# A change to a kernel

A Trainium2 kernel in raw Bass. Each change is traced through the code before it is run; then its result is given, and at the end why.

## The inputs

From the reference program:

~~~python
kernel_name = 'mk_conv_seq_d2_conv_nchw96_r2_7472c2'
~~~

The reference program's inputs, by name, type and shape:

~~~text
x: float32 [8, 48, 96, 96]
L0_conv_w_f: float32 [192, 96, 3, 3]
L0_conv_b_f: float32 [192]
L0_conv_w_b: float32 [192, 96, 3, 3]
L0_conv_b_b: float32 [192]
L0_conv_w_proj: float32 [48, 96]
L0_conv_gamma: float32 [48]
L0_conv_beta: float32 [48]
L1_conv_w_pw1: float32 [288, 48]
L1_conv_bn1_g: float32 [288]
L1_conv_bn1_b: float32 [288]
L1_conv_bn1_m: float32 [288]
L1_conv_bn1_v: float32 [288]
L1_conv_w_dw: float32 [288, 1, 3, 3]
L1_conv_bnd_g: float32 [288]
L1_conv_bnd_b: float32 [288]
L1_conv_bnd_m: float32 [288]
L1_conv_bnd_v: float32 [288]
L1_conv_w_pw2: float32 [48, 288]
L1_conv_bn2_g: float32 [48]
L1_conv_bn2_b: float32 [48]
L1_conv_bn2_m: float32 [48]
L1_conv_bn2_v: float32 [48]
L1_conv_w_mask: float32 [1, 48]
L1_conv_b_mask: float32 [1]
L1_conv_w_sal: float32 [288, 48]
L1_conv_b_sal: float32 [288]
~~~

## The kernel

This version passes the check below. Parts that the changes do not touch are left out, as marked.

~~~python
from contextlib import ExitStack
import numpy as np
import concourse.bass as bass
from concourse import mybir
F32 = mybir.dt.float32
F32R = mybir.dt.float32r
I32 = mybir.dt.int32
BF16 = mybir.dt.bfloat16
ACT = mybir.ActivationFunctionType
ALU = mybir.AluOpType
AX = mybir.AxisListType
B, C, H, W = 8, 48, 96, 96
HB = B // 2
HC = 48
HID = 288
P = 128
LO, HI = 0, 64
# ... lines 18 to 20 left out
HG = 96
NG = HID // HG
TOPK = 144
EPS = 1e-5
S1, T1, TAP, SD, TD, W2, NPAR = 0, 1, 2, 11, 12, 13, 64
UNITS = 3
UC = 64
# ... lines 28 to 32 left out
KEPT = 3
KEPT_PX = 2 * B * W
CONSTS = 3 * P + HG + 2 * UNITS * UC
ROW_B = B
P_IMAGES = (0, 4, 1, 5, 2, 6)
D_UNITS = (ROW_B, 3, 7)
D_IMAGES = D_UNITS[1:]
GROUPS = (0, 1, 3, 2)
W_A = 0
W_B = W_A + HB * P
W_DG = W_B + HB * 32
W_P2 = W_DG + len(P_IMAGES) * 9 * 32
FOLDED = 2 + 64
W_D2 = W_P2 + len(P_IMAGES) * 2 * FOLDED
W_B2 = W_D2 + len(D_IMAGES) * 64
W_PRM = W_B2 + 2 * P
W_PRB = W_PRM + 13 * (B + 1)
W_ZT = W_PRB + 4
WCOLS = W_ZT + 1
H1_PX = (CH + 2) * WP
SHARED = max(2 * KEPT * KEPT_PX, WCOLS + 5 * H1_PX + CPX)
def carved(shared, at, *shape):
# ... lines 55 to 57 left out
    flat = shared[:, at:at + size]
# ... lines 59 to 63 left out
def at_least(eng, sem, value):
    if not isinstance(value, int) or value > 0:
        eng.wait_ge(sem, value)
def recurrence(nc, x_steps, w_gates, w_kinds, h_rows, x_lanes, x_parts, x_copied, h_kept, w_proj, wp, wp_loaded):
    STEPS = H
    SETS = 8
    FULL = B * WP
    XC = 16
    XR = C - XC
    KEEP = 40.0
    with ExitStack() as ctx:
        def sb(name, shape, dt=F32):
            return ctx.enter_context(nc.sbuf_tensor(name, shape, dt))
        def sem(name):
            return ctx.enter_context(nc.semaphore(name))
# ... lines 79 to 84 left out
        state = [sb(f"state{e}", [P, 2, B, WP], F32R) for e in range(2)]
        x_both = [sb(f"x_both{e}", [P, B, WP], F32R) for e in range(2)]
        x_taps = [sb(f"x_taps{e}", [P, B, WP], F32R) for e in range(2)]
        x_last = [sb(f"x_last{e}", [P, B, WP], F32R) for e in range(2)]
        x_raw = [sb(f"x_raw{e}", [P, B, W]) for e in range(2)]
# ... lines 90 to 92 left out
        sig_o = [sb(f"sig_o{e}", [P, B, W]) for e in range(2)]
        h_new = [sb(f"h_new{e}", [P, B, W]) for e in range(2)]
# ... lines 95 to 141 left out
        def _(sp):
            def load_raw(t, e):
                for d in range(2):
                    a = x_steps[t, HI * d + XC:HI * d + C]
                    twice = bass.AP(tensor=a.tensor, offset=a.offset, ap=[[B * W, XR], [0, 2], [1, B * W]])
# ... lines 147 to 150 left out
            def shift(e):
                high = [x_both[e][HI * d:HI * d + HI:2].bitcast(F32).rearrange("p b w -> p (b w)") for d in range(2)]
                for d, a in enumerate(high):
                    own = x_taps[e][HI * d:HI * d + HI].bitcast(F32).rearrange("p b w -> p (b w)")[:, 0:FULL - 2]
                    two = bass.AP(tensor=a.tensor, offset=a.offset, ap=[a.ap[0], [1, 2], [1, FULL - 2]])
                    sp.dma_start(own, two).then_inc(taps_in[e], 16)
                for d, a in enumerate(high):
                    own = x_last[e][HI * d:HI * d + XR].bitcast(F32).rearrange("p b w -> p (b w)")
                    sp.dma_start(own, a).then_inc(last_in[e], 16)
            def store_h(i, e):
                for d in range(2):
                    two = i if d == 0 else i * -1 + (H // 2 - 1)
                    own = slice(HI * d, HI * d + HI)
                    row = e if d == 0 else 1 - e
                    if isinstance(two, int) and not KEPT <= two < H // 2 - KEPT:
                        to = h_kept[own, two if two < KEPT else two - H // 2 + 2 * KEPT, row]
                    else:
                        to = h_rows[two, own, row]
                    sp.dma_start(to, h_new[e][own]).then_inc(h_stored[e], 16)
# ... lines 170 to 214 left out
        def _(pe):
            pe.wait_ge(w_high_ready, 2)
            pe.wait_ge(ones_ready, 2)
            def product(p, d, m, w, n, moving, start=False, stop=False):
                own = slice(HI * d, HI * d + HI)
                return nc.tensor.matmul(gates[p][d][:, m, 0:NH], w[own, n, m, :], moving[own], start=start, stop=stop)
            def body(i, first, last):
                for e in range(2):
                    for p in range(2):
# ... lines 224 to 227 left out
                        at_least(pe, so_ready, q - 1)
# ... lines 229 to 260 left out
        def _(act):
# ... lines 262 to 264 left out
            nc.scalar.activation(w_part[:, 0, 0:1], state[0][:, 0, 0, 0:1].bitcast(F32), ACT.Copy)
            for d in range(2):
                act.wait_ge(w_loaded[d], 176)
            for part in (slice(4, 8), slice(0, 4)):
                nc.scalar.activation(w_high[:, part], w_raw[:, part], ACT.Copy).then_inc(w_high_ready, 1)
# ... lines 270 to 292 left out
        def _(dve):
# ... lines 294 to 302 left out
            def cast_x(u, e, loaded):
                dve.wait_ge(raw_in[e], loaded)
                nc.vector.tensor_copy(x_both[e][:, :, 1:1 + W], x_raw[e][:]).then_inc(x_cast, 1)
            def finish_x(u, e):
                dve.wait_ge(x_cast, u + 1)
                nc.vector.scalar_tensor_tensor(x_both[e][:, :, 1:1 + W], x_both[e][:, :, 1:1 + W].bitcast(F32), minus[:, 0:1],
                                               x_raw[e][:], ALU.mult, ALU.add).then_inc(x_ready, 1)
# ... lines 310 to 323 left out
            nc.vector.tensor_scalar(w_part[:], w_high[:, 7].bitcast(F32), kinds[:, 1:2], None, ALU.mult).then_inc(w_part_ready, 1)
            nc.vector.tensor_tensor(w_low[:, 4:7], w_raw[:, 4:7], w_high[:, 4:7].bitcast(F32), ALU.subtract).then_inc(w_low_ready, 1)
            dve.wait_ge(w_part_ready, 1)
            nc.vector.scalar_tensor_tensor(w_low[:, 7], w_raw[:, 7], kinds[:, 0:1], w_part[:], ALU.mult, ALU.add).then_inc(w_low_ready, 1)
# ... lines 328 to 333 left out
            def body(i, first, last):
                for e in range(2):
                    for p in range(2):
# ... lines 337 to 343 left out
                        nc.vector.tensor_tensor(f_c[p][:], sig_f[p][:], cell[p][:], ALU.mult).then_inc(fc_ready, 1)
# ... lines 345 to 347 left out
                        nc.vector.tensor_tensor(i_g[p][:], sig_i[p][:], tanh_g[p][:], ALU.mult).then_inc(ig_ready, 1)
                        dve.wait_ge(fc_ready, q + 1)
                        dve.wait_ge(ig_ready, q + 1)
                        nc.vector.tensor_tensor(cell[p][:], f_c[p][:], i_g[p][:], ALU.add).then_inc(cell_ready, 1)
                        dve.wait_ge(tc_ready, q + 1)
                        dve.wait_ge(so_ready, q + 1)
                        if p == 0:
                            if not (last and e == 1):
                                dve.wait_ge(next_in[e], 32 * (i + 1))
                            at_least(dve, h_stored[e], 32 * i)
                        nc.vector.tensor_tensor(h_new[e][:, halves(p)], sig_o[e][:, halves(p)], tanh_c[p][:],
                                                ALU.mult).then_inc(h_ready, 1)
# ... lines 360 to 364 left out
        def _(pool):
# ... lines 366 to 391 left out
            zeros = bass.AP(tensor=none.tensor, offset=none.offset, ap=[[0, 2], [1, 16 * B * W]])
# ... lines 393 to 400 left out
def projection(nc, h_rows, h_kept, wp, wp_loaded, y, stats):
    ROWS, BUFS = 2, 4
# ... lines 403 to 406 left out
    with ExitStack() as ctx:
        def sem(name):
            return ctx.enter_context(nc.semaphore(name))
        h_in = [ctx.enter_context(nc.sbuf_tensor(f"h_in{n}", [P, ROWS, B, W], F32)) for n in range(BUFS)]
# ... lines 411 to 414 left out
        def pair_at(i, n):
            if isinstance(i, int) and BUFS * i + n < HERE:
                place = BUFS * i + n
                return place if place < KEPT else place - HERE + H // 2
# ... lines 419 to 439 left out
        def _(pe):
            pe.wait_ge(wp_loaded, 16)
            def body(i):
                for k in range(TURN):
# ... lines 444 to 450 left out
                    at_least(pe, row_kept, TURN * (i - 1) + k + 1)
# ... lines 452 to 463 left out
                                         ps[:, k, 0:NH].rearrange("p (b r w) -> p b r w", b=HB, r=1),
                                         ACT.Identity).then_inc(row_kept, 1)
            turns(act, body)
        @block.vector
        def _(dve):
            def body(i):
                for k in range(TURN):
                    dve.wait_ge(row_kept, TURN * i + k + 1)
                    nc.vector.bn_stats(stats[:, bass.ds(row_at(i, k) * 6, 6)],
                                       y[:, :, bass.ds(row_at(i, k), 1), :]).then_inc(row_measured, 1)
# ... lines 474 to 480 stand in the diff
    BLOCK = 512
    BLOCKS = PX // BLOCK
    with ExitStack() as ctx:
        def sb(name, shape, dt=F32):
            return ctx.enter_context(nc.sbuf_tensor(name, shape, dt))
        def sem(name):
            return ctx.enter_context(nc.semaphore(name))
        pairing = sb("pairing", [P, P])
        nv = sb("nv", [P, 4, 8])
        half_stat = sb("half_stat", [P, 2])
# ... lines 491 to 496 left out
        x_in = [carved(shared, n * PART, PART) for n in range(BUFS)]
# ... lines 498 to 505 left out
        ident, ones = cst[:, P:2 * P], cst[:, 2 * P:3 * P]
        before = cst[:, 3 * P:3 * P + HG]
        sal = sb("sal", [HG, NG, B])
        spread = [sb(f"spread{n}", [HG, NG, HG]) for n in range(2)]
        above = sb("above", [HG, NG, B])
        chosen = sb("chosen", [HG, NG, B])
        scratch = sb("scratch", [HG, NG, HID])
        most = sb("most", [HG, 1])
        scales = sb("scales", [C, C])
        ps_s = ctx.enter_context(nc.psum_tensor("ps_s", [P, NG, B], F32))
        ps_b = [ctx.enter_context(nc.psum_tensor(f"ps_b{n}", [P, 512], F32)) for n in range(2)]
        ps_p = ctx.enter_context(nc.psum_tensor("ps_p", [P, NG, B], F32))
# ... lines 518 to 524 stand in the diff
        d, t = [0], [0]
        marks = {}
        def load(sp, i):
            sp.dma_start(x_in[i % BUFS][:], x_parts[i]).then_inc(x_loaded[i % BUFS], 16)
        def own(i):
            return y[:, i % HB].rearrange("p r w -> p (r w)")[:, i // HB * PART:(i // HB + 1) * PART]
        @block.sync
        def _(sp):
            sp.dma_start(pairing[:], consts[:, 0:P]).then_inc(pairing_loaded, 16)
            sp.dma_start(nv[:], norms).then_inc(nv_loaded, 16)
            sp.wait_ge(x_copied, 16 * 4 * PARTS)
# ... lines 536 to 549 left out
            for pair in range(HB):
                sp.dma_start(mask_rows[:, pair].rearrange("h (j x) -> j h x", x=BLOCK),
                             masks[32 * pair:32 * pair + BLOCKS]).then_inc(masks_stored, 16)
        @block.vector
        def _(dve):
# ... lines 555 to 561 left out
            then(nc.vector.scalar_tensor_tensor(moments[:, 1:2], half_stat[:, 0:1], half_stat[:, 0:1],
                                                half_stat[:, 1:2], ALU.mult, ALU.add))
# ... lines 564 to 568 left out
            nc.vector.tensor_scalar(ratio[:, 0:1], half_stat[:, 0:1], half_stat[:, 0:1], -1.0, ALU.mult,
                                    ALU.mult).then_inc(side_step, 1)
            dve.wait_ge(side_step, 2)
            then(nc.vector.tensor_tensor(nv[:, 0, 7:8], ratio[:, 0:1], half_stat[:, 1:2], ALU.add))
            then(nc.vector.tensor_scalar(tmp[:], nv[:, 0, :], EPS, None, ALU.add))
            dve.wait_ge(rooted, 1)
            then(nc.vector.reciprocal(ratio[:], root[:]))
            then(nc.vector.tensor_tensor(ratio[:], ratio[:], tmp[:], ALU.mult))
            then(nc.vector.tensor_tensor(ratio[:], ratio[:], root[:], ALU.add))
            then(nc.vector.tensor_scalar(root[:], ratio[:], 0.5, None, ALU.mult))
            then(nc.vector.reciprocal(ratio[:], root[:]))
            then(nc.vector.tensor_tensor(folded[:, 0, :], ratio[:], nv[:, 1, :], ALU.mult))
            nc.vector.tensor_tensor(tmp[:], folded[:, 0, :], nv[:, 3, :], ALU.mult).then_inc(side_step, 1)
            dve.wait_ge(side_step, 3)
            then(nc.vector.tensor_tensor(folded[:, 1, :], nv[:, 2, :], tmp[:], ALU.subtract))
            dve.wait_ge(mask_loaded, 48)
            nc.vector.tensor_scalar(limit[:, 1:2], limit[:, 0:1], -1.0, None, ALU.mult).then_inc(limit_ready, 1)
            for i in range(PARTS):
                dve.wait_ge(relued, i + 1)
                dve.wait_ge(x_loaded[i % BUFS], 16 * (i // BUFS) + 16)
                at = own(i)
                nc.vector.scalar_tensor_tensor(at, at, 1.0, x_in[i % BUFS][:], ALU.mult, ALU.add,
                                               accum_out=part_sums[:, i:i + 1]).then_inc(added, 1)
            dve.wait_ge(added, PARTS)
            nc.vector.tensor_reduce(sums[:], part_sums[:].rearrange("p (n b) -> p b n", b=HB), AX.X, ALU.add).then_inc(sums_ready, 1)
            def do(ins, wait=True):
                d[0] += 1
                ins.then_inc(dve_did, 1)
                if wait:
                    dve.wait_ge(dve_did, d[0])
            dve.wait_ge(loaded, 80)
            nc.vector.tensor_scalar(scales[:], ident[0:C, 0:C], folded[0:C, 0, 6:7], None, ALU.mult).then_inc(scales_ready, 1)
            for g in range(NG):
# ... lines 602 to 616 stand in the diff
                for g in range(NG):
                    do(nc.vector.tensor_scalar(scratch[:, g, :], ps_b[b % 2][0:HG, 0:HID], sal[:, g, b:b + 1], 0.0,
                                               ALU.is_gt, ALU.add, accum_out=above[:, g, b:b + 1]), False)
                marks["counted", b] = d[0]
            dve.wait_ge(dve_did, d[0])
            do(nc.vector.tensor_scalar(chosen[:], above[:], float(TOPK), None, ALU.is_lt))
            marks["chosen"] = d[0]
# ... lines 624 to 629 stand in the diff
            do(nc.vector.tensor_reduce(most[:], ps_t[0:HG], AX.X, ALU.max))
            dve.wait_ge(scales_spread, 1)
            for g in range(NG):
                nc.vector.tensor_tensor(par[:, g, W2:W2 + C], par[:, g, W2:W2 + C], ps_z[0:HG], ALU.mult).then_inc(w2_scaled, 1)
            dve.wait_ge(w2_scaled, NG)
            do(nc.vector.tensor_scalar(passes[0:1, 0:1], most[0:1], float(TOPK), 1.0, ALU.is_gt, ALU.add))
        @block.scalar
        def _(act):
            act.wait_ge(step, 6)
            nc.scalar.activation(root[:], tmp[:], ACT.Sqrt).then_inc(rooted, 1)
            act.wait_ge(step, 13)
            for i in range(PARTS):
                at = own(i)
                nc.scalar.activation(at, at, ACT.Relu, bias=folded[:, 1, 7:8],
                                     scale=folded[:, 0, 7:8]).then_inc(relued, 1)
            act.wait_ge(pe_did, 1)
# ... lines 646 to 651 stand in the diff
            pe.wait_ge(step, 3)
            nc.tensor.matmul(ps, pairing[:], moments[:], start=True, stop=True).then_inc(averaged, 1)
            pe.wait_ge(mask_loaded, 48)
            def block_of(j, pairs):
                for pair in pairs:
                    for half in range(2):
                        lanes = slice(64 * half, 64 * half + 64)
                        mm = nc.tensor.matmul(logits[32 * pair:32 * pair + 32, half, :], w_one[lanes, 31 - j:63 - j],
                                              y[lanes, pair].rearrange("p r w -> p (r w)")[:, BLOCK * j:BLOCK * (j + 1)],
                                              start=(j == 0), stop=(j == BLOCKS - 1), skip_group_check=True)
# ... lines 662 to 670 left out
            def did(mm, name):
                mm.then_inc(pe_did, 1)
                t[0] += 1
                assert t[0] == marks_pe(*name), name
            pe.wait_ge(loaded, 80)
            pe.wait_ge(sums_ready, 1)
            for g in range(NG):
                for half in range(2):
                    mm = nc.tensor.matmul(ps_s[0:HG, g, HB * half:HB * half + HB], ws[:, half, g, :], sums[:],
                                          start=(g == 0 and half == 0), stop=(g == NG - 1 and half == 1),
                                          skip_group_check=True)
            did(mm, ("sal", 0))
# ... lines 683 to 689 stand in the diff
                    ("spread", b))
                if b < 3:
                    block_of(BLOCKS - 3 + b, (2, 3))
            pe.wait_ge(dve_did, marks["chosen"])
            first = True
            for g in range(NG):
                for k in range(g + 1):
                    nc.tensor.matmul(ps_p[0:HG, g, :], (before if k == g else ones)[0:HG, 0:HG], chosen[:, k, :],
                                     start=first, stop=(g == NG - 1 and k == g), skip_group_check=True)
                    first = False
            for g in range(NG):
                mm = nc.tensor.matmul(ps_t[0:HG, :], ones[0:HG, 0:HG], chosen[:, g, :], start=(g == 0), stop=(g == NG - 1))
            did(mm, ("places", 0))
        @block.gpsimd
        def _(pool):
            nc.gpsimd.memset(w_one[:], 0.0).then_inc(one_clear, 1)
def marks_pe(what, n):
    if what == "sal":
        return 1
    if what == "spread":
# ... lines 710 to 716 stand in the diff
        def sb(name, shape, dt=F32):
# ... lines 718 to 729 stand in the diff
        ps_tail = ctx.enter_context(nc.psum_tensor("ps_tail", [P, 512], F32))
# ... lines 731 to 738 stand in the diff
            return bass.AP(tensor=ap.tensor, offset=ap.offset, ap=[ap.ap[0], [0, count]] + list(ap.ap[1:]))
        @block.sync
        def _(sp):
            n = sp.value_load(passes[0:1, 0:1], min_val=1, max_val=2)
            with sp.If(n > 1):
                sp.wait_ge(cleared, 2)
# ... lines 745 to 750 stand in the diff
        def _(pool):
            def program(q):
                nc.gpsimd.memset(tile(q)[:, W_B:W_B + HB * 32], 0.0)
                nc.gpsimd.memset(tile(q)[:, W_P2:W_PRM], 0.0).then_inc(cleared, 1)
            program(0)
            n = pool.value_load(passes[0:1, 0:1], min_val=1, max_val=2)
            with pool.If(n > 1):
                program(1)
        @block.tensor
        def _(pe):
            def program(q):
                for k, b in enumerate(ORDER):
                    pair, half = b % HB, b // HB
                    if half == 0:
                        pe.wait_ge(onehot_ready, (B + 1) * q + k + 2)
                        at_least(pe, w1_copied, HB * q + pair - 1)
                        for g in range(NG):
                            for h in range(2):
                                mm = nc.tensor.matmul(ps_w[pair % 2][64 * h:64 * h + 64, 0:TOPK], w1[:, g, :],
# ... lines 770 to 783 stand in the diff
                                                  par[:, g, :], start=(g == 0), stop=(g == NG - 1), skip_group_check=True)
                    mm.then_inc(gathered, 1)
                at_least(pe, last_copied, q)
                pe.wait_ge(onehot_ready, (B + 1) * (q + 1))
                for turn in range(2):
                    for g in range(NG):
                        for i in range(HB):
                            lane = 32 * ((i + 2 * turn) % HB)
                            mm = nc.tensor.matmul(ps_tail[lane:lane + 32, NPAR * turn:NPAR * (turn + 1)],
                                                  onehot_b[:, g, i, :, :], par[:, g, :],
                                                  start=(g == 0), stop=(g == NG - 1), skip_group_check=True)
                mm.then_inc(tail_gathered, 1)
            n = pe.value_load(passes[0:1, 0:1], min_val=1, max_val=2)
            program(0)
            with pe.If(n > 1):
                program(1)
        @block.scalar
        def _(act):
            def program(q):
                act.wait_ge(cleared, q + 1)
                for pair in range(HB):
                    act.wait_ge(w1_gathered, HB * q + pair + 1)
                    got = ps_w[pair % 2]
                    nc.scalar.activation(tile(q)[:, W_A + P * pair:W_A + P * (pair + 1)], got[:, 0:P], ACT.Copy)
                    for half in range(2):
# ... lines 809 to 830 stand in the diff
                    one.then_inc(onehot_ready, 1)
                dve.wait_ge(onehot_ready, (B + 1) * q + B)
                for g in range(NG):
                    one = nc.vector.tensor_copy(onehot_b[:, g].rearrange("p i h k -> p h i k"),
                                                onehot[:, g, :, P:TOPK].rearrange("p (h i) k -> p h i k", h=2))
                one.then_inc(onehot_ready, 1)
                dve.wait_ge(cleared, q + 1)
                for k, b in enumerate(ORDER):
                    dve.wait_ge(gathered, B * q + k + 1)
                    got = ps_q[k % 2]
# ... lines 841 to 855 stand in the diff
                        taps = bass.AP(tensor=col.tensor, offset=col.offset, ap=list(col.ap) + [[0, 32]])
                        to = W_DG + 32 * 9 * u
                        nc.vector.tensor_tensor(w[:, to:to + 32 * 9].rearrange("p (t k) -> p t k", t=9),
                                                repeated(ident32[:], 9), taps, ALU.mult).then_inc(diagonal, 1)
                    else:
                        u = D_IMAGES.index(b)
                        nc.vector.tensor_copy(w[:, W_D2 + 64 * u:W_D2 + 64 * u + C], got[:, W2:W2 + C]).then_inc(copied_out, 1)
                dve.wait_ge(tail_gathered, q + 1)
                nc.vector.tensor_copy(w[:, W_PRM + 13 * B:W_PRM + 13 * B + 13], ps_tail[:, 0:W2])
                for turn in range(2):
                    for half in range(2):
                        to = W_B2 + P * turn + 64 * half
                        nc.vector.tensor_scalar(w[:, to:to + C], ps_tail[:, NPAR * turn + W2:NPAR * turn + W2 + C],
                                                half_of[:, half:half + 1], None, ALU.mult)
                for x in range(2):
                    for h in range(2):
                        own = slice(64 * h, 64 * h + 64)
                        turn = x ^ h
                        nc.vector.tensor_copy(w[own, W_PRB + 2 * x:W_PRB + 2 * x + 2],
                                              ps_tail[own, NPAR * turn + SD:NPAR * turn + TD + 1])
                if q == 0:
                    nc.vector.tensor_copy(w[:, W_ZT:W_ZT + 1], folded[:, 1, 6:7]).then_inc(last_copied, 1)
                else:
                    nc.vector.memset(w[:, W_ZT:W_ZT + 1], 0.0).then_inc(last_copied, 1)
            program(0)
            n = dve.value_load(passes[0:1, 0:1], min_val=1, max_val=2)
            with dve.If(n > 1):
                program(1)
def bottleneck(nc, shared, y, out_lanes, packs, passes, mask_rows, masks_stored):
    NP, ND, NZ = len(P_IMAGES) // 2, len(D_UNITS), len(GROUPS)
    JOBS = 9
    with ExitStack() as ctx:
        def sb(name, shape, dt=F32):
            return ctx.enter_context(nc.sbuf_tensor(name, shape, dt))
        def sem(name):
            return ctx.enter_context(nc.semaphore(name))
        mask = sb("mask", [P, CPX], BF16)
        wt = carved(shared, 0, WCOLS)
        h1 = [carved(shared, WCOLS + H1_PX * n, CH + 2, WP) for n in range(5)] + [sb("h1_5", [P, CH + 2, WP])]
        h1p, h1d = h1[0:4], h1[4:6]
        acc = [sb(f"acc{n}", [P, CPX]) for n in range(ND)]
        h2p = [carved(shared, WCOLS + 5 * H1_PX, 2, NH)] + [sb(f"h2p{n}", [P, 2, NH]) for n in (1, 2)]
# ... lines 898 to 913 left out
        def par(unit, col):
# ... lines 915 to 940 left out
        def pair_of(b, c):
            return NP * c + P_IMAGES.index(b) // 2
        def h1_of(b, c):
            if b in P_IMAGES:
                return h1p[P_IMAGES.index(b) % 2 + 2 * (pair_of(b, c) % 2)]
            return h1d[(ND * c + D_UNITS.index(b)) % 2]
        def over_passes(eng, one_pass):
            one_pass(0)
            n = eng.value_load(passes[0:1, 0:1], min_val=1, max_val=2)
# ... lines 950 to 953 left out
        def _(sp):
# ... lines 955 to 972 left out
            npass = sp.value_load(passes[0:1, 0:1], min_val=1, max_val=2)
            with sp.If(npass > 1):
                sp.wait_ge(out_added, 16 * (ALL_Z - 1))
                sp.wait_ge(late_added, 16)
                sp.dma_start(wt[:], packs).then_inc(w_in, 16)
# ... lines 978 to 980 left out
        def _(pe):
            def one_pass(o):
                J, D, PU, Z = ALL_JOBS * o, ALL_D * o, ALL_P * o, ALL_Z * o
                def begin(j, bank):
                    if j not in (1, 2):
                        at_least(pe, relu1_done, 2 * (J + j) + bank)
                def pw1(c, pair, r):
                    j = job(c, pair, r)
                    lo, hi, _ = span(c, r)
                    for half in range(2):
                        own = slice(64 * half, 64 * half + 64)
                        begin(j, half)
                        mm = nc.tensor.matmul(bank_of(j, half)[:, 0:(hi - lo) * W], wt[own, W_A + P * pair:W_A + P * (pair + 1)],
                                              y[own, pair, lo:hi, :], start=True, stop=True)
                    mm.then_inc(pw1_done, 1)
                def pw1_b(c):
                    for r in range(2):
                        lo, hi, _ = span(c, r)
                        begin(job_b(c), r)
                        for pair in range(HB):
                            mm = nc.tensor.matmul(bank_of(job_b(c), r)[32 * pair:32 * pair + 32, 0:(hi - lo) * W],
                                                  wt[:, W_B + 32 * pair:W_B + 32 * (pair + 1)],
                                                  y[:, pair, lo:hi, :], start=True, stop=True)
                    mm.then_inc(pw1_done, 1)
                def taps(c, k, these):
# ... lines 1006 to 1009 left out
                    for tap in these:
                        dy, dx = divmod(tap, 3)
                        for m in range(2):
                            for x in range(2):
                                to = W_DG + 32 * (9 * (2 * k + x) + tap)
                                for i in range(2):
                                    for b in range(2):
                                        own = slice(64 * i + 32 * b, 64 * i + 32 * b + 32)
                                        lane = 64 * m + 32 * (b ^ x)
                                        mm = nc.tensor.matmul(psd[lane:lane + 32, 2 * x + i, 0:NH], wt[own, to:to + 32],
                                                              h1p[2 * (s % 2) + x][own, dy + 4 * m:dy + 4 * m + 4, dx:dx + W],
                                                              start=(tap == 0), stop=(tap == 8), skip_group_check=True)
                    if these[-1] == 8:
                        mm.then_inc(taps_done, 1)
                def pw2(c, g):
                    n, pair = group(c, g), GROUPS[g]
# ... lines 1026 to 1030 left out
                    if pair < NP:
                        s = NP * c + pair
                        pe.wait_ge(relu2p_done, 2 * (PU + s) + 3)
                        for i in range(2):
                            for half in range(2):
                                for m in range(2):
                                    own = slice(64 * m, 64 * m + 64)
                                    to = W_P2 + FOLDED * (2 * (2 * pair + half) + i) + 2
                                    mm = nc.tensor.matmul(to_sums[64 * half:64 * half + 64, m, 0:NH], wt[own, to:to + 64],
                                                          h2p[(2 * s + half) % 3][own, i, :], start=(i == 0), stop=False,
                                                          skip_group_check=True)
                        mm.then_inc(h2p_read, 1)
                    else:
                        pe.wait_ge(relu2_done, D + ND * c + D_UNITS.index(pair + HB) + 2)
                        for m in range(2):
                            for half in range(2):
                                d = D_UNITS.index(pair + HB * half)
                                to = W_D2 + 64 * D_IMAGES.index(pair + HB * half)
                                nc.tensor.matmul(to_sums[64 * half:64 * half + 64, m, 0:NH], wt[:, to:to + 64],
                                                 acc[d][:, m * NH:(m + 1) * NH], start=True, stop=False,
                                                 skip_group_check=True)
                    if pair < NP:
                        pe.wait_ge(relu2_done, D + ND * c + 2)
                    for m in range(2):
                        lane = 32 * ((pair + 2 * m) % HB)
                        mm = nc.tensor.matmul(to_sums[:, m, 0:NH], wt[lane:lane + 32, W_B2 + P * m:W_B2 + P * (m + 1)],
                                              h2b[lane:lane + 32, m, :], start=False, stop=True, skip_group_check=True)
# ... lines 1058 to 1101 left out
        def _(act):
# ... lines 1103 to 1107 left out
            def one_pass(o):
                J, D, PU, Z = ALL_JOBS * o, ALL_D * o, ALL_P * o, ALL_Z * o
                none = bass.AP(tensor=zero[:].tensor, offset=zero[:].offset, ap=[zero[:].ap[0], [0, W]])
                def clear_edge(h1, c, r):
                    if c == 0 and r == 0:
                        nc.scalar.activation(h1[:, 0, 1:1 + W], none, ACT.Copy)
                    if c == NCH - 1 and r == 1:
                        nc.scalar.activation(h1[:, CH + 1, 1:1 + W], none, ACT.Copy)
                def free(b, c):
                    if b in P_IMAGES:
# ... lines 1118 to 1122 left out
                def keep(b, c, r, bank):
# ... lines 1124 to 1126 left out
                    return nc.scalar.activation(h1[:, first:first + hi - lo, 1:1 + W],
                                                bank[:, 0:(hi - lo) * W].rearrange("p (r w) -> p r w", w=W), ACT.Relu,
                                                bias=par(b, T1), scale=par(b, S1))
                def relu1(c, pair, r):
                    j = job(c, pair, r)
                    act.wait_ge(pw1_done, J + j + 2)
                    for half in range(2):
                        b = pair + HB * half
# ... lines 1135 to 1142 left out
                def product(c, s, j):
# ... lines 1144 to 1149 left out
                    nc.scalar.activation(rows(acc[s][:]), window(h1d[d % 2], 0), ACT.Copy,
                                         scale=par(D_UNITS[s], TAP)).then_inc(prod_done, 1)
                def relu2(c, s):
# ... lines 1153 to 1155 left out
                    if s:
                        b = D_UNITS[s]
                        nc.scalar.activation(a[:], a[:], ACT.Relu, bias=par(b, TD), scale=par(b, SD)).then_inc(relu2_done, 1)
# ... lines 1159 to 1161 left out
                    nc.scalar.activation(h2b[:, 0, :], a[:, 0:NH], ACT.Relu, bias=par(ROW_B, TD), scale=par(ROW_B, SD))
                    for x in range(2):
                        own, to = slice(64 * x, 64 * x + 64), slice(64 * (1 - x), 64 * (1 - x) + 64)
                        col = W_PRB + 2 * x
                        last = nc.scalar.activation(h2b[to, 1, :], a[own, NH:2 * NH], ACT.Relu, bias=wt[own, col + 1:col + 2],
                                                    scale=wt[own, col:col + 1])
                    last.then_inc(relu2_done, 1)
                def relu2p(c, k, x):
# ... lines 1170 to 1172 left out
                    at_least(act, h2p_read, PU + s - 1 + x)
                    for i in range(2):
                        col = W_P2 + FOLDED * (2 * (2 * k + x) + i)
                        last = nc.scalar.activation(h2p[(2 * s + x) % 3][:, i, :], psd[:, 2 * x + i, 0:NH], ACT.Relu,
                                                    bias=wt[:, col + 1:col + 2], scale=wt[:, col:col + 1])
# ... lines 1178 to 1216 left out
        def _(dve):
            dve.sem_inc(acc_done, 1)
            dve.sem_inc(zm_done, 1)
            def one_pass(o):
                D, Z = ALL_D * o, ALL_Z * o
                TAPS = 8
                def add_taps(c, s, these):
# ... lines 1224 to 1226 left out
                    for tap in these:
# ... lines 1228 to 1230 left out
                        nc.vector.scalar_tensor_tensor(a, window(h1d[d % 2], tap), par(D_UNITS[s], TAP + tap), a, ALU.mult,
                                                       ALU.add).then_inc(acc_done if tap == TAPS else chain, 1)
                def masked(c, g):
# ... lines 1234 to 1236 left out
                    if n != LATE:
                        at_least(dve, out_added, 16 * ((ALL_Z - 1) * o + n - (n == LAST)))
                    zm, m = (v[:].rearrange("p (m n) -> p m n", m=2) for v in (z_late if n == LATE else z, mask))
                    nc.vector.scalar_tensor_tensor(zm, sums_of(n)[:, :, 0:NH], wt[:, W_ZT:W_ZT + 1], m, ALU.add,
                                                   ALU.mult).then_inc(zm_done, 1)
# ... lines 1242 to 1261 left out
        def _(pool):
            pool.wait_ge(masks_stored, 16 * HB)
# ... lines 1264 to 1267 left out
            def one_pass(o):
                Z = ALL_Z * o
                for n in range(ALL_Z):
# ... lines 1271 to 1276 left out
                    pool.dma_start(out_lanes[:, at:at + CPX], (z_late if late else z)[0:HI + C],
                                   accum_op=ALU.add).then_inc(late_added if late else out_added, 16)
# ... lines 1279 to 1281 left out
def build(nc, x_steps, x_lanes, w_gates, w_kinds, w_proj, norms, consts, w_sal, b_sal, hid, w_pw1, w_mask, b_mask, out):
    h_rows = nc.dram_tensor("h_rows", [H // 2, P, 2, B, W], F32).ap()
    packs = nc.dram_tensor("packs", [P, WCOLS], F32).ap()
    mask_rows = nc.dram_tensor("mask_rows", [2, HB, PX], BF16).ap()
    x_parts = nc.dram_tensor("x_parts", [X_PARTS, P, X1_PART], F32).ap()
    with ExitStack() as ctx:
        def sb(name, shape, dt=F32):
            return ctx.enter_context(nc.sbuf_tensor(name, shape, dt))
        x_copied, wp_loaded = (ctx.enter_context(nc.semaphore(name)) for name in ("x_copied", "wp_loaded"))
        shared = sb("shared", [P, SHARED])
        wp = sb("wp", [P, 64])
        h_kept = carved(shared, 0, 2 * KEPT, 2, B, W)
        recurrence(nc, x_steps, w_gates, w_kinds, h_rows, x_lanes, x_parts, x_copied, h_kept, w_proj, wp, wp_loaded)
        sums = sb("sums", [P, HB])
        folded = sb("folded", [P, 2, 8])
        passes = sb("passes", [1, 1], I32)
        packs_stored = ctx.enter_context(nc.semaphore("packs_stored"))
        masks_stored = ctx.enter_context(nc.semaphore("masks_stored"))
        y = sb("y", [P, HB, H, W])
        with ExitStack() as own:
            stats = own.enter_context(nc.sbuf_tensor("stats", [P, 6 * H], F32))
            projection(nc, h_rows, h_kept, wp, wp_loaded, y, stats)
            cst = own.enter_context(nc.sbuf_tensor("cst", [P, CONSTS], F32))
# ... lines 1305 to 1310 stand in the diff
            def prefetch(sp):
# ... lines 1312 to 1319 stand in the diff
           L1_conv_bnd_g, L1_conv_bnd_b, L1_conv_bnd_m, L1_conv_bnd_v, L1_conv_w_pw2,
           L1_conv_bn2_g, L1_conv_bn2_b, L1_conv_bn2_m, L1_conv_bn2_v, L1_conv_w_mask, L1_conv_b_mask,
           L1_conv_w_sal, L1_conv_b_sal):
    import concourse.bacc as bacc
    from concourse.bass_utils import run_bass_kernel_spmd
    def arr(a):
        return np.ascontiguousarray(a)
    def halves(a):
        out = np.zeros((P,) + a.shape[1:], np.float32)
        out[LO:LO + C] = a
# ... lines 1330 to 1360 left out
    for kind, (one, mid, two) in enumerate(((L1_conv_bn1_v, L1_conv_bnd_v, L1_conv_bn2_v),
# ... lines 1362 to 1364 left out
        norms[0:HG, kind, 0:NG] = arr(one).reshape(NG, HG).T
# ... lines 1366 to 1371 left out
    for half in range(2):
        for other in range(2):
            consts[64 * half + np.arange(C), 64 * other + np.arange(C)] = 0.5
# ... lines 1375 to 1377 left out
    place = np.full((units, UC), -2.0, np.float32)
    place[:, :C] = np.arange(units * C).reshape(units, C)
    consts[:, 3 * P + HG:] = place.reshape(-1)
# ... lines 1381 to 1385 left out
    hid = np.zeros((HG, NG, NPAR), np.float32)
# ... lines 1387 to 1396 left out
    x_steps = np.zeros((H, HI + C, B, W), np.float32)
# ... lines 1398 to 1410 left out
    got = r.results[0]["out"].reshape(HI + C, HB, H, W)
    return np.concatenate([got[first:first + C].transpose(1, 0, 2, 3) for first in (LO, HI)])
~~~

## The check

Each version is built for the chip and then run in the instruction-level simulator with its race detector on. The run must end, and the outputs must be finite and agree with the reference within bounds. A version can fail by a data race, a semaphore race, a deadlock, NaN or inf, wrong values, a read of memory that it has not written, or a refusal by the build. The simulator fills memory that was never written with NaN and refuses most reads of bytes that still belong to an earlier tile.

## Change 1, to the kernel above

~~~diff
--- before.py
+++ after.py
@@ -474,7 +474,7 @@
             turns(dve, body)
             dve.wait_ge(row_measured, H)
 def residual(nc, shared, y, stats, consts, norms, x_parts, x_copied, sums, folded, prefetch, w_mask, b_mask, mask_rows, masks_stored,
-             cst, ws, bs, par, loaded, place, passes):
+             cst, ws, bs, par, loaded, place, passes, ident32, half_of):
     PART = X1_PART
     PARTS = X_PARTS
     BUFS = 6
@@ -518,7 +518,7 @@
         ps_z = ctx.enter_context(nc.psum_tensor("ps_z", [P, C], F32))
         ps_t = ctx.enter_context(nc.psum_tensor("ps_t", [P, B], F32))
         ps = ps_t[:, 0:2]
-        sums_ready = sem("sums_ready")
+        sums_ready, spread_ready = sem("sums_ready"), sem("spread_ready")
         scales_ready, scales_spread, w2_scaled = (sem(n) for n in ("scales_ready", "scales_spread", "w2_scaled"))
         dve_did, pe_did, act_did = (sem(n) for n in ("dve_did", "pe_did", "act_did"))
         block = ctx.enter_context(nc.Block())
@@ -602,15 +602,7 @@
                 do(nc.vector.tensor_copy(par[:, g, S1:T1 + 1], folded[0:HG, :, g]), False)
                 do(nc.vector.tensor_copy(par[:, g, SD:TD + 1], folded[0:HG, :, NG + g]), False)
             dve.wait_ge(act_did, NG)
-            def spread_out(b):
-                for g in range(NG):
-                    do(nc.vector.tensor_scalar(spread[b % 2][:, g, :], ident[0:HG, 0:HG], sal[:, g, b:b + 1], None,
-                                               ALU.mult), False)
-                marks["spread", b] = d[0]
-            spread_out(0)
             for b in range(B):
-                if b + 1 < B:
-                    spread_out(b + 1)
                 dve.wait_ge(pe_did, marks_pe("spread", b))
                 if b:
                     dve.wait_ge(dve_did, marks["counted", b - 1])
@@ -624,6 +616,8 @@
             dve.wait_ge(limit_ready, 1)
             dve.wait_ge(logits_done, 1)
             nc.vector.tensor_scalar(masks, logits[:], limit[:, 1:2], None, ALU.is_ge).then_inc(masks_ready, 1)
+            nc.vector.tensor_reduce(ident32[:], ident.rearrange("p (k c) -> p c k", k=4), AX.X, ALU.add)
+            nc.vector.tensor_reduce(half_of[:], ident.rearrange("p (i h k) -> p h i k", i=HB, h=2), AX.XY, ALU.add)
             dve.wait_ge(pe_did, marks_pe("places", 0))
             do(nc.vector.scalar_tensor_tensor(place[:], ps_p[0:HG], 1.0, chosen[:], ALU.add, ALU.mult))
             do(nc.vector.tensor_scalar(place[:], place[:], -1.0, None, ALU.add))
@@ -646,6 +640,13 @@
             for g in range(NG):
                 nc.scalar.activation(sal[:, g, :], ps_s[0:HG, g, :], ACT.Sigmoid, bias=bs[:, g:g + 1],
                                      scale=1.0 / PX).then_inc(act_did, 1)
+            act.wait_ge(act_did, NG)
+            for b in range(B):
+                if b >= 2:
+                    act.wait_ge(pe_did, marks_pe("spread", b - 2))
+                for g in range(NG):
+                    one = nc.scalar.activation(spread[b % 2][:, g, :], ident[0:HG, 0:HG], ACT.Copy, scale=sal[:, g, b:b + 1])
+                one.then_inc(spread_ready, 1)
         @block.tensor
         def _(pe):
             pe.wait_ge(pairing_loaded, 16)
@@ -683,7 +684,7 @@
             pe.wait_ge(scales_ready, 1)
             nc.tensor.matmul(ps_z[0:HG, :], ones[0:C, 0:HG], scales[:], start=True, stop=True).then_inc(scales_spread, 1)
             for b in range(B):
-                pe.wait_ge(dve_did, marks["spread", b])
+                pe.wait_ge(spread_ready, b + 1)
                 if b >= 2:
                     pe.wait_ge(dve_did, marks["counted", b - 2])
                 did(nc.tensor.matmul(ps_b[b % 2][0:HG, 0:HID], ones[0:HG, 0:HG], spread[b % 2][:], start=True, stop=True),
@@ -710,7 +711,7 @@
         return 2 + n
     if what == "places":
         return 2 + B
-def gather(nc, shared, cst, par, w1, place, folded, packs, packs_stored, passes):
+def gather(nc, shared, cst, par, w1, place, folded, packs, packs_stored, passes, ident32, half_of):
     ORDER = [pair + HB * half for pair in range(HB) for half in range(2)]
     FOLD = C + 2
     with ExitStack() as ctx:
@@ -718,12 +719,9 @@
             return ctx.enter_context(nc.sbuf_tensor(name, shape, dt))
         def sem(name):
             return ctx.enter_context(nc.semaphore(name))
-        ident = cst[:, P:2 * P]
         ranks = sb("ranks", [HG, TOPK])
         onehot = sb("onehot", [HG, NG, B, TOPK])
         onehot_b = sb("onehot_b", [HG, NG, HB, 2, 16])
-        ident32 = sb("ident32", [P, 32])
-        half_of = sb("half_of", [P, 2])
         wt, spare = (carved(shared, n * WCOLS, WCOLS) for n in range(2))
         ps_w = [ctx.enter_context(nc.psum_tensor(f"ps_w{n}", [P, 512], F32)) for n in range(2)]
         ps_q = [ctx.enter_context(nc.psum_tensor(f"ps_q{n}", [P, 512], F32)) for n in range(2)]
@@ -731,8 +729,11 @@
         cleared, ranked, onehot_ready, w1_gathered, gathered, tail_gathered, w1_copied, copied_out, params_ready = (
             sem(n) for n in ("cleared", "ranked", "onehot_ready", "w1_gathered", "gathered", "tail_gathered", "w1_copied",
                              "copied_out", "params_ready"))
-        diagonal, last_copied = sem("diagonal"), sem("last_copied")
+        diagonal, last_copied, folds_copied = sem("diagonal"), sem("last_copied"), sem("folds_copied")
         block = ctx.enter_context(nc.Block())
+        ODD = len(P_IMAGES) // 2
+        def odd_before(n):
+            return min(max(n, 0) // 2, ODD)
         def tile(q):
             return spare if q else wt
         def repeated(ap, count):
@@ -745,6 +746,7 @@
                 sp.wait_ge(w1_copied, 2 * HB)
                 sp.wait_ge(diagonal, 2 * len(P_IMAGES))
                 sp.wait_ge(last_copied, 2)
+                sp.wait_ge(folds_copied, 2 * ODD)
                 sp.dma_start(packs, spare[:]).then_inc(packs_stored, 16)
                 sp.wait_ge(packs_stored, 16)
         @block.gpsimd
@@ -770,14 +772,9 @@
                                                       onehot[:, g, pair + HB * h, :], start=(g == 0), stop=(g == NG - 1),
                                                       skip_group_check=True)
                         mm.then_inc(w1_gathered, 1)
-                    at_least(pe, copied_out, B * q + k - 1)
-                    if b in P_IMAGES:
-                        for i in range(2):
-                            for g in range(NG):
-                                for m in range(2):
-                                    nc.tensor.matmul(ps_q[k % 2][64 * m:64 * m + 64, NPAR * (i + 1):NPAR * (i + 1) + FOLD],
-                                                     onehot[:, g, b, 64 * i:64 * i + 64], par[:, g, SD:SD + FOLD],
-                                                     start=(g == 0), stop=(g == NG - 1), skip_group_check=True)
+                    at_least(pe, params_ready, B * q + k - 1)
+                    at_least(pe, copied_out, (B - ODD) * q + max(k - 1, 0) - odd_before(k - 1))
+                    at_least(pe, folds_copied, ODD * q + odd_before(k - 1))
                     for g in range(NG):
                         for m in range(2):
                             mm = nc.tensor.matmul(ps_q[k % 2][64 * m:64 * m + 64, 0:NPAR], onehot[:, g, b, 64 * m:64 * m + 64],
@@ -809,22 +806,29 @@
                         own, to = slice(64 * half, 64 * half + 64), W_B + 32 * pair + 16 * half
                         last = nc.scalar.activation(tile(q)[own, to:to + 16], got[own, P:TOPK], ACT.Copy)
                     last.then_inc(w1_copied, 1)
+                    if pair < ODD:
+                        k = 2 * pair + 1
+                        act.wait_ge(gathered, B * q + k + 1)
+                        to = W_P2 + 2 * FOLDED * k
+                        for i in range(2):
+                            for lane in range(0, P, 32):
+                                other = 64 * i + (lane % 64 ^ 32)
+                                one = nc.scalar.activation(tile(q)[lane:lane + 32, to + FOLDED * i:to + FOLDED * i + FOLD],
+                                                           ps_q[k % 2][other:other + 32, SD:SD + FOLD], ACT.Copy)
+                        one.then_inc(folds_copied, 1)
             n = act.value_load(passes[0:1, 0:1], min_val=1, max_val=2)
             program(0)
             with act.If(n > 1):
                 program(1)
         @block.vector
         def _(dve):
-            nc.vector.tensor_reduce(ident32[:], ident.rearrange("p (k c) -> p c k", k=4), AX.X, ALU.add).then_inc(ranked, 1)
-            nc.vector.tensor_reduce(half_of[:], ident.rearrange("p (i h k) -> p h i k", i=HB, h=2), AX.XY,
-                                    ALU.add).then_inc(ranked, 1)
             def program(q):
                 w = tile(q)
                 at = 3 * P + HG + q * UNITS * UC
                 units = cst[0:HG, at:at + UNITS * UC].rearrange("p (u k) -> p u k", u=UNITS)[:, :, 0:C]
                 at_least(dve, tail_gathered, q)
                 nc.vector.tensor_copy(ranks[:].rearrange("p (u k) -> p u k", u=UNITS), units).then_inc(ranked, 1)
-                dve.wait_ge(ranked, q + 3)
+                dve.wait_ge(ranked, q + 1)
                 for b in ORDER:
                     for g in range(NG):
                         one = nc.vector.tensor_scalar(onehot[:, g, b, :], ranks[:], place[:, g, b:b + 1], None, ALU.is_equal)
@@ -841,15 +845,13 @@
                     nc.vector.tensor_copy(w[:, W_PRM + 13 * b:W_PRM + 13 * b + 13], got[:, 0:W2]).then_inc(params_ready, 1)
                     if b in P_IMAGES:
                         u = P_IMAGES.index(b)
-                        folds = got[:, NPAR:3 * NPAR].rearrange("p (i c) -> p i c", i=2)[:, :, 0:FOLD]
                         to = W_P2 + 2 * FOLDED * u
-                        fold_to = w[:, to:to + 2 * FOLDED].rearrange("p (i c) -> p i c", i=2)[:, :, 0:FOLD]
                         if u % 2 == 0:
-                            nc.vector.tensor_copy(fold_to, folds).then_inc(copied_out, 1)
-                        else:
-                            for lane in range(0, P, 32):
-                                other = lane ^ 32
-                                one = nc.vector.tensor_copy(fold_to[lane:lane + 32], folds[other:other + 32])
+                            for i in range(2):
+                                for m in range(2):
+                                    one = nc.vector.tensor_copy(
+                                        w[64 * m:64 * m + 64, to + FOLDED * i:to + FOLDED * i + FOLD],
+                                        got[64 * i:64 * i + 64, SD:SD + FOLD])
                             one.then_inc(copied_out, 1)
                         dve.wait_ge(params_ready, B * q + k + 1)
                         col = w[:, W_PRM + 13 * b + TAP:W_PRM + 13 * b + TAP + 9]
@@ -1305,6 +1307,8 @@
             par = own.enter_context(nc.sbuf_tensor("par", [HG, NG, NPAR], F32))
             w1 = own.enter_context(nc.sbuf_tensor("w1", [HG, NG, 64], F32))
             place = own.enter_context(nc.sbuf_tensor("place", [HG, NG, B], F32))
+            ident32 = own.enter_context(nc.sbuf_tensor("ident32", [P, 32], F32))
+            half_of = own.enter_context(nc.sbuf_tensor("half_of", [P, 2], F32))
             ws = own.enter_context(nc.sbuf_tensor("ws", [P, 2, NG, HG], F32))
             bs = own.enter_context(nc.sbuf_tensor("bs", [HG, NG], F32))
             loaded = own.enter_context(nc.semaphore("selection_loaded"))
@@ -1312,8 +1316,8 @@
                 for to, src in ((cst, consts), (ws, w_sal), (bs, b_sal), (par, hid), (w1, w_pw1)):
                     sp.dma_start(to[:], src).then_inc(loaded, 16)
             residual(nc, shared, y, stats, consts, norms, x_parts, x_copied, sums, folded, prefetch, w_mask, b_mask, mask_rows,
-                     masks_stored, cst, ws, bs, par, loaded, place, passes)
-            gather(nc, shared, cst, par, w1, place, folded, packs, packs_stored, passes)
+                     masks_stored, cst, ws, bs, par, loaded, place, passes, ident32, half_of)
+            gather(nc, shared, cst, par, w1, place, folded, packs, packs_stored, passes, ident32, half_of)
         bottleneck(nc, shared, y, out, packs, passes, mask_rows, masks_stored)
 def kernel(x, L0_conv_w_f, L0_conv_b_f, L0_conv_w_b, L0_conv_b_b, L0_conv_w_proj, L0_conv_gamma, L0_conv_beta,
            L1_conv_w_pw1, L1_conv_bn1_g, L1_conv_bn1_b, L1_conv_bn1_m, L1_conv_bn1_v, L1_conv_w_dw,
~~~

### Trace

1. Hunks in order.
- `residual` gains `ident32`, `half_of`, and a new semaphore `spread_ready`.
- DVE's `spread_out` and its `marks["spread", b]` go. DVE gains two `tensor_reduce` into `ident32` and `half_of`.
- ACT gains the loop that writes `spread[b % 2]`. PE waits on `spread_ready` instead of `dve_did`.
- `gather` gets the two tensors as arguments and drops its local ones. `folds_copied`, `ODD` and `odd_before` are new, and SP waits `folds_copied` 6.
- PE drops the fold matmuls into `ps_q` columns 64 and up, and waits on three semaphores.
- ACT copies the folds of odd images from `ps_q[k % 2]`, and DVE those of even images. `ranked` goes from q+3 to q+1.
- `build` allocates `ident32` and `half_of` in `own`.

2. Is `spread` written from ready data? ACT does `act.wait_ge(act_did, NG)` after its three Sigmoids, so `sal` has landed before it serves as a scale pointer. `ident` lies in `cst`. ACT has passed `pe_did` 1, which PE raises only after `loaded` 80. Copy with a pointer scale also stands in the bottleneck's `scale=par(D_UNITS[s], TAP)`. The value is 1*sal or 0*sal, exact, so the comparison `ps_b > sal` sees the same numbers as before.

3. Slot reuse of `spread`. At b=0 and b=1 there is no wait. At b=2 ACT waits `pe_did` 2, the product of b=0, which read `spread[0]`. At b=7 it waits `pe_did` 7, the product of b=5. PE waits `spread_ready` b+1, raised on the last g of each b. ScalarE is strict FIFO, so the earlier two g are done. PE at b=2 also waits `marks["counted", 0]`, while DVE at b=0 waits only for the product of b=0. There is no cycle, and 8 increments serve 8 waits.

4. Do removed DVE increments break a count? `d[0]` is counted during tracing, so "counted" and "chosen" shift together. PE is traced after DVE. No printed line reads `marks["spread", ...]` any longer. `sal` is still guarded for DVE by `dve.wait_ge(act_did, NG)`.

5. `ident32` and `half_of`: who writes them before gather reads? DVE in `residual`, after `loaded` 80. They carry no increment, but later `do(...)` operations on the same in-order engine complete and are waited for, and the block ends before gather. The shapes are [128,32] and [128,2], the same expressions as the removed ones. In gather the total is unchanged; in `residual` it grows by about 136 bytes, where the large `onehot` (13824 bytes) is absent. Space is no concern.

6. `ranked` now gets one increment per program: q=0 waits 1 and q=1 waits 2. This matches.

7. Fold values. Formerly lane 64m+l of block i held unit 64i+l. Now `ps_q` partition 64m+l holds unit 64m+l in columns 0:64. DVE copies `got[64*i:64*i+64, SD:SD+FOLD]` to partitions 64m, which is the same. SD+FOLD is 11+50 = 61, below 64. For odd images, lane 0, i=1 gives other = 64+32 = 96, unit 96. The old code took `folds[32]` with i=1, unit 64+32 = 96. Lane 96, i=0: 96%64=32, ^32=0, unit 0; the old code took `folds[64]`, unit 0. Equal. k=2*pair+1 is 1, 3, 5 for images 4, 5, 6, whose `P_IMAGES` indices are 1, 3, 5. The destinations are right.

8. Counts for reusing `ps_q`. `copied_out` comes at k=0, 2, 4, 6, 7, so 5 = B-ODD; `folds_copied` at k=1, 3, 5; `params_ready` at every k. At k=2 PE waits params 1, copied 1-0 = 1, folds 0: image 0 is released. At k=3: params 2, copied 2-1 = 1, folds 1: image 4 (k=1) is released by both readers. At k=7: params 6, copied 6-3 = 3, folds 3. At q=1, k=0: params 7, copied 5, folds 3; every one is reached by program 0. PE's writes are ordered after both readers.

9. Is there a cycle through ACT? After `w1_copied` of pair p, ACT waits `gathered` 2p+2. PE at k=2p+1 needs folds odd_before(2p) = p, made in earlier pairs. PE at k=2p+2 needs `w1_copied` p. Neither depends on ACT's current wait. SP waits w1 8, diagonal 12, last 2, folds 6, all reachable. ACT's writes into W_P2 follow `cleared` q+1.

10. Two readers of one bank. For odd k, take k=1. DVE does `dve.wait_ge(gathered, B * q + k + 1)`, then `tensor_copy(w[:, W_PRM + 13 * b ...], got[:, 0:W2])` with got = `ps_q[1]`, all 128 partitions. ACT does `act.wait_ge(gathered, B * q + k + 1)`, then reads `ps_q[k % 2][other:other + 32, SD:SD + FOLD]`, the same `ps_q[1]`. `ps_q[1]` is [P, 512] F32, 2 KiB, exactly one bank. Does anything order the two? ACT never waits on `params_ready`, and DVE never waits on `folds_copied`; the latter is seen only by PE and SP. Both are released by the same `gathered` value 2.

11. Is a read against a read harmless? The Trainium skill's PSUM page says no: ScalarE and VectorE reading one bank and quadrant together raise `PSUM_COLLISION`, reads against reads included, and colliding readers mostly get wrong data. ACT's first reads, at other = 32, 0, 32, 0 for i=0, cover quadrants 1 and 0, and i=1 covers 3 and 2, while DVE reads all four. The same pair meets again at k=3 and k=5. Formerly only DVE read `ps_q`, so this is new. At even k ACT reads `ps_w` alone and DVE alone reads `ps_q[0]`, so there is no meeting there.

12. Weighing. Counts, values, slots and space close. The one open place is the ACT and DVE access to `ps_q[1]`, released by one increment with no edge between them. It involves no write, so a detector that looks only for writes would let it through. By the bank rule it is an unordered conflict on every odd image. The forecast is a bank conflict, with a pass as the close alternative.

Verdict before the run: it fails with a data race (chance of passing: 46 in 100).

### Result

The version failed with a data race.

~~~text
PsumBankConflict: PSUM bank conflict (core 0): DVE READ(ps_q1) and the earlier Activation READ(ps_q1) both use PSUM bank 3, partitions 0-31, and nothing orders them: the earlier instruction is Activation instruction #1897 and engine DVE is only synchronized with Activation instructions through #1890.
Prior Instruction I-3226 : ACT Activation out=[dt.float32@shared_set+898564:[[9334, 32], [1, 50]]] in=[dt.float32@ps_q1_set+11:[[512, 32], [1, 50]], 0, 1, 0] func=ActivationFunctionType.Copy 
Current Instruction I-3350 : DVE TensorCopy wait:S[gathered]>=2 out=[dt.float32@shared_set+3596:[[9334, 128], [1, 13]]] in=[dt.float32@ps_q1_set:[[512, 128], [1, 13]]]  update:S[params_ready]++1
~~~

## Trying a fix

Step 10 found it: `ps_q1` is bank 3; Activation #1897 is ACT's fold read at offset 11 (`SD`), and I-3350 is DVE's parameter copy behind `gathered` 2. The repair must order these two readers; DVE's `params_ready` increment already marks its only odd-image read of the bank.

~~~diff
--- before.py
+++ after.py
@@ -810,4 +810,5 @@
                         k = 2 * pair + 1
                         act.wait_ge(gathered, B * q + k + 1)
+                        act.wait_ge(params_ready, B * q + k + 1)
                         to = W_P2 + 2 * FOLDED * k
                         for i in range(2):
~~~

At k = 1, 3, 5 ACT now reads after DVE's copy. DVE's next read of `ps_q[1]` follows a PE product that waited for `folds_copied`, so both directions close, also with q = 1. DVE reaches its increment without waiting for these folds, so no cycle appears, and the count B * q + k + 1 matches. No space is added. The remaining risk is a fault after the first conflict, which the stopped run could not show. Chance of passing: 88 in 100.

The patched version passed the check.

The pass confirms that the ACT wait closes the conflict in the simulator; whether `program(1)` ran is not shown, and the patched version was not run on a chip. The patch is a cure: it orders the two readers and keeps the change. At k=1, 3 and 5 ACT's fold copies, and what stands behind them on ACT's queue, now come after DVE's parameter copy. "Its only odd-image read" holds there; at k=7 DVE also copies `got[:, W2:W2 + C]`, but ACT does not read.

## Why change 1 failed

The deciding rule comes from the checker's message and the Trainium skill's PSUM page: two engines in one bank and quadrant need an order, reads included. The page says the chip raises `PSUM_COLLISION` and the run ends with status 1004, so an overlap would harm a chip run. Before the change only DVE read `ps_q` in the printed lines, which left no second reader to order.

The trace in hindsight. Step 10 decided it, and step 11 supplied the rule that reads against reads count.

Recounted: `ps_q` reuse at k=7 needs `params_ready` 6, `copied_out` 3, `folds_copied` 3; q=1, k=0 needs 7, 5, 3; `other` for i=0 runs 32, 0, 32, 0.

Step 12 left open whether the checker looks only for writes; the message, READ against READ, settles that. The first run stopped there. The patched version passed with only the ACT wait added, so the check found no second fault on the paths that ran.

To carry over. When part of a PSUM tile's evacuation moves from VectorE to ScalarE, check that the two engines' reads of one bank and quadrant are ordered against each other, not only each after the matmul and before the bank's reuse. The same holds for any accesses of two different engines to one bank and quadrant, reads or writes, even where they touch different columns.
